# A change to a kernel

A Trainium2 kernel in raw Bass. Each change is traced through the code before it is run; then its result is given, and at the end why.

## The inputs

The reference program's inputs, by name, type and shape:

~~~text
dense_ctx: float32 [1024, 16]
ids: int32 [1024, 32]
tbl_0: float32 [12500, 16]
tbl_1: float32 [1250, 16]
tbl_2: float32 [12500, 16]
tbl_3: float32 [125000, 16]
tbl_4: float32 [12500, 16]
tbl_5: float32 [1250, 16]
tbl_6: float32 [1250, 16]
tbl_7: float32 [1000, 16]
tbl_8: float32 [1000, 16]
tbl_9: float32 [1250, 16]
tbl_10: float32 [12500, 16]
tbl_11: float32 [12500, 16]
tbl_12: float32 [125000, 16]
tbl_13: float32 [125000, 16]
tbl_14: float32 [1250, 16]
tbl_15: float32 [12500, 16]
tbl_16: float32 [12500, 16]
tbl_17: float32 [125000, 16]
tbl_18: float32 [1250, 16]
tbl_19: float32 [1000, 16]
tbl_20: float32 [1000, 16]
tbl_21: float32 [125000, 16]
tbl_22: float32 [125000, 16]
tbl_23: float32 [125000, 16]
tbl_24: float32 [125000, 16]
tbl_25: float32 [1000, 16]
tbl_26: float32 [12500, 16]
tbl_27: float32 [125000, 16]
tbl_28: float32 [12500, 16]
tbl_29: float32 [1250, 16]
tbl_30: float32 [125000, 16]
tbl_31: float32 [1000, 16]
W_top1: float32 [208, 512]
b_top1: float32 [512]
W_top2: float32 [512, 256]
b_top2: float32 [256]
W_top3: float32 [256, 1]
L0_rec_W0: float32 [32, 32, 64]
L0_rec_W1: float32 [32, 64, 64]
L0_rec_W2: float32 [32, 64, 64]
~~~

## The kernel

This version passes the check below.

~~~python
from contextlib import ExitStack
from itertools import islice
import concourse.bass as bass
from concourse import mybir
F32 = mybir.dt.float32
I32 = mybir.dt.int32
ALU = mybir.AluOpType
ACT = mybir.ActivationFunctionType
AX_X = mybir.AxisListType.X
P = 128
BATCH = 1024
FIELDS = 32
DIM = 16
MAPS = 64
DENSE = 16
HID1, HID2 = 512, 256
ROWS = [12500, 1250, 12500, 125000, 12500, 1250, 1250, 1000, 1000, 1250, 12500, 12500, 125000, 125000, 1250,
        12500, 12500, 125000, 1250, 1000, 1000, 125000, 125000, 125000, 125000, 1000, 12500, 125000, 12500,
        1250, 125000, 1000]
COLS = BATCH * DIM
HALF = 512
PAIR = 2 * HALF
ROWS_OF = [32, 32] + [64] * 15
STEPS = len(ROWS_OF)
FIRST_ROW = [sum(ROWS_OF[:s]) for s in range(STEPS + 1)]
QUART = P // FIELDS
GATHERS_OF = [n // QUART for n in ROWS_OF]
GATHERS = max(GATHERS_OF)
TILES = FIELDS * MAPS // P
SHIFT = [13, 14, 15, 16] + list(range(1, 13))
LOW = 4
GROUP = 2
BLOCK = 2 * PAIR
X0_ROWS = FIELDS + max(SHIFT)
RING_COLUMNS = 24 * PAIR
RING = 4
POOL_RING = 4
POOL_OF = {0: (0, 0), 1: (0, 0), 2: (2, 3), STEPS - 2: (5, 4), STEPS - 1: (5, 4)}
POOL_COUNT = [POOL_OF.get(s, (3, 3)) for s in range(STEPS)]
POOL_BEFORE = {0: [], 2: [3, 5], 3: [2, 3, 5], 4: [2, 3, 4, 5], 5: [2, 3, 4, 5, 5]}
GATHERED_FIRST = 54
GATHERS_AFTER = {1: [1, 1, 8], 2: [1, 1, 4]}
MORE_GATHERS = {(2, 1): [1, 9]}
AHEAD = {0: (12, 16)}
def width(s):
    return DIM * ROWS_OF[s]
def half(s):
    return width(s) // 2
def pool_tiles(s, l):
    return list(range(TILES - POOL_COUNT[s][l - 1], TILES)) if l else []
def groups_of(s, l):
    tiles = list(range(TILES - POOL_COUNT[s][l - 1])) if l else list(range(LOW))
    return [tiles[i:i + GROUP] for i in range(0, len(tiles), GROUP)]
STAGES = [(0, 0)] + [x for s in range(STEPS) for x in ((s, 1), (s + 1, 0), (s, 2)) if x[0] < STEPS]
NUMBER = {x: n for n, x in enumerate(STAGES)}
def before(x):
    return sum(len(groups_of(*y)) for y in STAGES[:NUMBER[x]])
def after(x):
    return before(x) + len(groups_of(*x))
def pool_before(x):
    return sum(len(pool_tiles(*y)) for y in STAGES[:NUMBER[x]])
def pool_after(x):
    return pool_before(x) + len(pool_tiles(*x))
LAST = STEPS - 1
CHUNKS = [(0, 5), (5, 9), (9, 13), (13, 16), (16, 17)]
FINAL = len(CHUNKS) - 1
FIRST_A, FIRST_B, SECOND_A, SECOND_B, THIRD = range(5)
PIECES = {}
for c, (_, end) in enumerate(CHUNKS[:FINAL]):
    for piece in (FIRST_A, FIRST_B, SECOND_A, SECOND_B, THIRD):
        PIECES.setdefault(end + min(piece, CHUNKS[c + 1][1] - end - 1), []).append((c, piece))
CHUNK_ROWS = [FIRST_ROW[end] - FIRST_ROW[a] for a, end in CHUNKS]
CHUNK_B = max(CHUNK_ROWS)
def runs(c):
    a, end = CHUNKS[c]
    cuts = [a] + [s for s in range(a + 1, end) if ROWS_OF[s] != ROWS_OF[s - 1]] + [end]
    return list(zip(cuts, cuts[1:]))
def inputs_after(c):
    return sum(2 * 3 * len(runs(i)) for i in range(c + 1)) - (2 if c == FINAL else 0)
H1_TILES, H2_TILES = HID1 // P, HID2 // P
SIGNALS_OF_CHUNK = 5
PIECES_OF_CHUNK = H1_TILES + H2_TILES + 1
def taken_before(s):
    return sum(2 if piece in (FIRST_A, FIRST_B) else 1 for i in range(s) for _, piece in PIECES.get(i, []))
def summed2_after(s):
    return FIRST_ROW[min(s + 1, LAST)] // 2 + (1 if s == LAST else 0)
def copies_after(s, l):
    return 4 * sum(1 for i in range(s + 1) if pool_tiles(i, l + 1))
def first_column(s, j):
    return TILES * DIM * FIRST_ROW[s] + width(s) * j
def tile_columns(s, j, count=1):
    at = first_column(s, j) % RING_COLUMNS
    return slice(at, at + width(s) * count)
def moved(s):
    return BLOCK // width(s)
def landed(s, j):
    return 16 * sum(1 for i in range(s % 2, s + 1, 2) if TILES // moved(i) > j // moved(s))
def last_in_place(s, j):
    a = first_column(s, j) - RING_COLUMNS
    found = [(i, t) for i in range(s + 1) for t in range(TILES)
             if a < first_column(i, t) + width(i) and first_column(i, t) < a + BLOCK]
    by_pool = [x for x in found if x[1] in pool_tiles(x[0], 2)]
    by_vector = [x for x in found if x not in by_pool]
    return by_vector[-1:], by_pool[-1:]
def rows_at(s):
    return X0_ROWS * DIM * FIRST_ROW[s]
def cin_tower_kernel(nc, table, ids, id_offset, dense_t, w0_a, w0_b, w0_sq, w1, w2,
                     wt1_a, wt1_b, bt1, wt2, bt2, wt3, x0_rows, out):
    with ExitStack() as ctx:
        def sb(name, shape, dt=F32):
            return ctx.enter_context(nc.sbuf_tensor(name, shape, dt))
        def psum(name, shape):
            return ctx.enter_context(nc.psum_tensor(name, shape, F32))
        def sem(name):
            return ctx.enter_context(nc.semaphore(name))
        ids_sb = sb("ids_sb", [P, BATCH // QUART], I32)
        off_sb = sb("off_sb", [P, 1], I32)
        row_sb = sb("row_sb", [P, BATCH // QUART], I32)
        emb = sb("emb", [P, 2, GATHERS * DIM])
        w0s_sb = sb("w0s_sb", [P, LOW, MAPS])
        wsq_sb = sb("wsq_sb", [P, MAPS])
        w1_sb = sb("w1_sb", [P, TILES, MAPS])
        w2_sb = sb("w2_sb", [P, TILES, MAPS])
        x0g = sb("x0g", [P, PAIR])
        x0bc = sb("x0bc", [P, RING_COLUMNS])
        prod = sb("prod", [P, RING, GROUP, PAIR])
        squares = sb("squares", [P, PAIR])
        pool_prod = sb("pool_prod", [P, POOL_RING, PAIR])
        x1_sb = sb("x1_sb", [P, PAIR])
        x2_sb = sb("x2_sb", [P, PAIR])
        relu = sb("relu", [P, 3, HALF])
        z = sb("z", [P, 3, BATCH // 2])
        zt_a = sb("zt_a", [P, CHUNK_B])
        zt_b = sb("zt_b", [MAPS + DENSE, BATCH])
        wt1a_sb = sb("wt1a_sb", [P, HID1])
        wt1b_sb = sb("wt1b_sb", [MAPS + DENSE, HID1])
        wt2_sb = sb("wt2_sb", [P, H1_TILES, HID2])
        h1 = sb("h1", [P, H1_TILES, CHUNK_B])
        h2 = sb("h2", [P, H2_TILES, CHUNK_B])
        y_sb = sb("y_sb", [1, CHUNK_B])
        wt3_sb = sb("wt3_sb", [P, HID2 // P])
        bt1_sb = sb("bt1_sb", [P, HID1 // P])
        bt2_sb = sb("bt2_sb", [P, HID2 // P])
        w0a_in = pool_prod[:, 0, 0:LOW * MAPS].rearrange("p (t k) -> p t k", k=MAPS)
        w0b_in = pool_prod[:, 1, 0:LOW * MAPS].rearrange("p (t k) -> p t k", k=MAPS)
        wsq_in = pool_prod[:, 2, 0:MAPS]
        y_ps = [psum(f"y{i}_ps", [P, HALF]) for i in range(2)]
        x1_ps = psum("x1_ps", [P, 2, HALF])
        x2_ps = psum("x2_ps", [P, 2, HALF])
        x0g_ps = psum("x0g_ps", [P, 2, HALF])
        final_ps = [x0g_ps[:, 0, :], x0g_ps[:, 1, :], x1_ps[:, 0, :], x1_ps[:, 1, :]]
        ids_in = sem("ids_in")
        weights_in = sem("weights_in")
        mlp_in = sem("mlp_in")
        rows_done = sem("rows_done")
        gathered = [sem(f"gathered{i}") for i in range(2)]
        scratch_out = [sem(f"scratch_out{i}") for i in range(2)]
        x0g_in = sem("x0g_in")
        bc_in = [[sem(f"bc_in{i}_{g}") for g in range(TILES // GROUP)] for i in range(2)]
        w0_ready = sem("w0_ready")
        x0g_placed = sem("x0g_placed")
        squared = sem("squared")
        squares_used = sem("squares_used")
        products = sem("products")
        products_used = sem("products_used")
        pool_products = sem("pool_products")
        pool_products_used = sem("pool_products_used")
        spread_done = [sem(f"spread{l}_done") for l in range(2)]
        copied = [sem(f"copied{l}") for l in range(2)]
        relu_done = [sem(f"relu{l}_done") for l in range(3)]
        summed = [sem(f"summed{l}") for l in range(3)]
        zt_ready = sem("zt_ready")
        zt_last = sem("zt_last")
        mlp_mm = sem("mlp_mm")
        mlp_act = sem("mlp_act")
        stored = sem("stored")
        def y_bank(x):
            return y_ps[NUMBER[x] % 2]
        block = ctx.enter_context(nc.Block())
        @block.sync
        def _(sp):
            def store_rows(s):
                turn, c = s % 2, DIM * GATHERS_OF[s]
                sp.wait_ge(gathered[turn], 16 * sum(GATHERS_OF[turn:s + 1:2]))
                for a, b in ((0, FIELDS), (FIELDS, X0_ROWS)):
                    rows = bass.AP(x0_rows.tensor, rows_at(s) + a * width(s), [[c, QUART * (b - a)], [1, c]])
                    sp.dma_start(rows, emb[0:QUART * (b - a), turn, 0:c]).then_inc(scratch_out[turn], 16)
            def load_x0g(s):
                sp.wait_ge(scratch_out[s % 2], 32 * (s // 2 + 1))
                if s > 0:
                    sp.wait_ge(x0g_placed, s)
                    sp.wait_ge(squared, s)
                rows = bass.AP(x0_rows.tensor, rows_at(s),
                               [[width(s), FIELDS], [QUART * width(s), QUART], [1, width(s)]])
                sp.dma_start(x0g[:, 0:width(s)], rows).then_inc(x0g_in, 16)
            def wait_free(s, j):
                by_vector, by_pool = last_in_place(s, j)
                for i, t in by_vector:
                    sp.wait_ge(products, before((i, 2)) + t // GROUP + 1)
                for i, t in by_pool:
                    sp.wait_ge(pool_products, pool_before((i, 2)) + pool_tiles(i, 2).index(t) + 1)
            def load_tiles(s):
                store_at, load_at = AHEAD.get(s, (TILES, TILES))
                for j in range(0, TILES + 1, moved(s)):
                    if s + 1 < STEPS:
                        if j == store_at:
                            store_rows(s + 1)
                        if j == load_at:
                            load_x0g(s + 1)
                    if j == TILES:
                        break
                    wait_free(s, j)
                    rows = bass.AP(x0_rows.tensor, rows_at(s) + SHIFT[j] * width(s),
                                   [[width(s), FIELDS], [0, QUART], [1, BLOCK]])
                    sp.dma_start(x0bc[:, tile_columns(s, j, moved(s))], rows
                                 ).then_inc(bc_in[s % 2][j // moved(s)], 16)
            sp.dma_start(ids_sb[:], ids).then_inc(ids_in, 16)
            sp.dma_start(off_sb[:], id_offset).then_inc(ids_in, 16)
            for dst, src in ((w0a_in, w0_a), (w0b_in, w0_b), (wsq_in, w0_sq), (w1_sb[:], w1), (w2_sb[:], w2)):
                sp.dma_start(dst, src).then_inc(weights_in, 16)
            store_rows(0)
            load_x0g(0)
            for s in range(STEPS):
                load_tiles(s)
                for dst, src in {2: ((wt1a_sb[:], wt1_a),),
                                 3: ((wt1b_sb[:], wt1_b), (wt3_sb[:], wt3), (bt1_sb[:], bt1), (bt2_sb[:], bt2)),
                                 4: ((wt2_sb[:], wt2), (zt_b[MAPS:, :], dense_t))}.get(s, ()):
                    sp.dma_start(dst, src).then_inc(mlp_in, 16)
            sp.wait_ge(stored, 16 * len(CHUNKS))
        @block.gpsimd
        def _(pool):
            all_gathers = iter([(s, n) for s in range(STEPS) for n in range(GATHERS_OF[s])])
            def gather(count):
                for s, n in islice(all_gathers, count):
                    turn, at = s % 2, FIRST_ROW[s] // QUART + n
                    if n == 0 and s >= 2:
                        pool.wait_ge(scratch_out[turn], 32 * (s // 2))
                    pool.indirect_dma_start(emb[:, turn, DIM * n:DIM * (n + 1)], None, table,
                                            bass.IndirectOffsetOnAxis(row_sb[:, at:at + 1], 0)
                                            ).then_inc(gathered[turn], 16)
            def layer(s, l, x):
                if not pool_tiles(s, l):
                    return
                gathers = MORE_GATHERS.get((s, l), GATHERS_AFTER[l])
                pool.wait_ge(copied[l - 1], copies_after(s, l - 1))
                for k, j in enumerate(pool_tiles(s, l)):
                    pool.wait_ge(bc_in[s % 2][j // moved(s)], landed(s, j))
                    n = pool_before((s, l)) + k
                    if n >= POOL_RING:
                        pool.wait_ge(pool_products_used, n - POOL_RING + 1)
                    pool.tensor_tensor(pool_prod[:, n % POOL_RING, 0:width(s)], x0bc[:, tile_columns(s, j)],
                                       x[:, 0:width(s)], ALU.mult).then_inc(pool_products, 1)
                    if k < len(gathers):
                        gather(gathers[k])
            pool.wait_ge(ids_in, 32)
            for cols in (slice(0, GATHERS_OF[0]), slice(GATHERS_OF[0], BATCH // QUART)):
                pool.tensor_tensor(row_sb[:, cols], ids_sb[:, cols],
                                   off_sb[:].to_broadcast([P, cols.stop - cols.start]), ALU.add).then_inc(rows_done, 1)
            pool.wait_ge(rows_done, 1)
            gather(GATHERS_OF[0])
            pool.wait_ge(rows_done, 2)
            gather(GATHERED_FIRST - GATHERS_OF[0])
            pool.wait_ge(w0_ready, 2)
            for s in range(STEPS):
                layer(s, 1, x1_sb)
                layer(s, 2, x2_sb)
        @block.vector
        def _(dve):
            def product(s, n, group, x, h=None):
                if n >= RING and h != 1:
                    dve.wait_ge(products_used, n - RING + 1)
                count = len(group)
                halves = slice(0, 2) if h is None else slice(h, h + 1)
                tiles = x0bc[:, tile_columns(s, group[0], count)].rearrange("p (t c) -> p t c", t=count)
                out, left = (t.rearrange("p t (h c) -> p t h c", h=2)[:, :, halves, :]
                             for t in (prod[:, n % RING, 0:count, 0:width(s)], tiles))
                right = x[:, halves, 0:half(s)].unsqueeze(1).to_broadcast(list(left.shape))
                made = dve.tensor_tensor(out, left, right, ALU.mult)
                if h != 0:
                    made.then_inc(products, 1)
            def layer0(s):
                dve.wait_ge(x0g_placed, s + 1)
                for g, group in enumerate(groups_of(s, 0)):
                    dve.wait_ge(bc_in[s % 2][group[0] // moved(s)], landed(s, group[0]))
                    product(s, before((s, 0)) + g, group, x0g_ps)
            def layer(s, l, x):
                for g, group in enumerate(groups_of(s, l)):
                    if l == 1:
                        dve.wait_ge(bc_in[s % 2][group[0] // moved(s)], landed(s, group[0]))
                    n = before((s, l)) + g
                    if g == 0:
                        for h in range(2):
                            dve.wait_ge(spread_done[l - 1], 4 * s + 2 * h + 2)
                            product(s, n, group, x, h)
                    else:
                        product(s, n, group, x)
            def sums(s, l):
                if l == 2:
                    dve.wait_ge(relu_done[2], summed2_after(LAST))
                else:
                    dve.wait_ge(relu_done[l], s + 1)
                dve.tensor_reduce(z[:, l, FIRST_ROW[s] // 2:FIRST_ROW[s + 1] // 2],
                                  relu[:, l, 0:half(s)].rearrange("p (b d) -> p b d", d=DIM), AX_X,
                                  ALU.add).then_inc(summed[l], 1)
            def last_input():
                dve.wait_ge(summed[2], 1)
                for h in range(2):
                    rows = ROWS_OF[LAST] // 2
                    at = FIRST_ROW[LAST] + rows * h
                    dve.tensor_copy(zt_b[0:MAPS, at:at + rows],
                                    z[MAPS * h:MAPS * (h + 1), 2, FIRST_ROW[LAST] // 2:]).then_inc(zt_last, 1)
            dve.wait_ge(weights_in, 16 * 5)
            dve.tensor_tensor(w0s_sb[:], w0a_in, w0b_in, ALU.add).then_inc(w0_ready, 1)
            dve.tensor_scalar(wsq_sb[:], wsq_in, 1.0 / QUART, None, ALU.mult).then_inc(w0_ready, 1)
            layer0(0)
            for s in range(STEPS):
                layer(s, 1, x1_ps)
                if s < LAST:
                    layer0(s + 1)
                sums(s, 0)
                layer(s, 2, x2_ps)
                sums(s, 1)
            sums(LAST, 2)
            last_input()
        @block.scalar
        def _(act):
            def place_x0g(s):
                act.wait_ge(x0g_in, 16 * (s + 1))
                if s > 0:
                    act.wait_ge(products, after((s - 1, 0)))
                taken = taken_before(s - 1)
                if taken > 0:
                    act.wait_ge(mlp_act, taken)
                act.activation(x0g_ps[:, :, 0:half(s)], x0g[:, 0:width(s)].rearrange("p (h c) -> p h c", h=2),
                               ACT.Copy).then_inc(x0g_placed, 1)
            def square(s):
                if s > 0:
                    act.wait_ge(squares_used, s)
                act.activation(squares[:, 0:width(s)], x0g[:, 0:width(s)], ACT.Square).then_inc(squared, 1)
            def finish(s, l, x=None, x_sb=None):
                ps = y_bank((s, l))
                act.wait_ge(products_used, after((s, l)))
                if x is not None:
                    for h in range(2):
                        for copy in range(2):
                            act.activation(x[MAPS * copy:MAPS * (copy + 1), h, 0:half(s)],
                                           ps[MAPS * h:MAPS * (h + 1), 0:half(s)], ACT.Relu
                                           ).then_inc(spread_done[l], 1)
                if l == 2 and s < LAST:
                    for b in range(ROWS_OF[s] // 2):
                        cols, at = slice(DIM * b, DIM * (b + 1)), FIRST_ROW[s] // 2 + b
                        act.activation(relu[:, l, cols], ps[:, cols], ACT.Relu,
                                       accum_out=z[:, l, at:at + 1]).then_inc(relu_done[l], 1)
                    return
                if s > 0 and l < 2:
                    act.wait_ge(summed[l], s)
                act.activation(relu[:, l, 0:half(s)], ps[:, 0:half(s)], ACT.Relu).then_inc(relu_done[l], 1)
                if x is not None and pool_tiles(s, l + 1):
                    act.wait_ge(relu_done[l], s + 1)
                    for h in range(2):
                        for copy in range(2):
                            act.activation(x_sb[MAPS * copy:MAPS * (copy + 1), half(s) * h:half(s) * (h + 1)],
                                           relu[MAPS * h:MAPS * (h + 1), l, 0:half(s)], ACT.Copy
                                           ).then_inc(copied[l], 1)
            def mlp_input(c, layers):
                first = FIRST_ROW[CHUNKS[c][0]]
                for l in layers:
                    if l == 2:
                        act.wait_ge(relu_done[2], summed2_after(CHUNKS[c][1] - 1))
                    else:
                        act.wait_ge(summed[l], CHUNKS[c][1])
                    for a, end in runs(c):
                        rows = slice(FIRST_ROW[a], FIRST_ROW[end])
                        dst = zt_b[0:MAPS, rows] if l == 2 else (
                            zt_a[MAPS * l:MAPS * (l + 1), rows.start - first:rows.stop - first])
                        dst = dst.rearrange("p (s h b) -> p s h b", s=end - a, h=2)
                        for h in range(2):
                            src = z[MAPS * h:MAPS * (h + 1), l, rows.start // 2:rows.stop // 2]
                            act.activation(dst[:, :, h, :], src.rearrange("p (s b) -> p s b", s=end - a),
                                           ACT.Copy).then_inc(zt_ready, 1)
            def hidden1(c, j, signal, ps):
                act.wait_ge(mlp_mm, SIGNALS_OF_CHUNK * c + signal)
                act.activation(h1[:, j, 0:CHUNK_ROWS[c]], ps, ACT.Relu, bias=bt1_sb[:, j:j + 1]).then_inc(mlp_act, 1)
            def hidden2(c, j, signal, ps):
                act.wait_ge(mlp_mm, SIGNALS_OF_CHUNK * c + signal)
                act.activation(h2[:, j, 0:CHUNK_ROWS[c]], ps, ACT.Relu, bias=bt2_sb[:, j:j + 1]).then_inc(mlp_act, 1)
            def output(c, signal, ps):
                n, first = CHUNK_ROWS[c], FIRST_ROW[CHUNKS[c][0]]
                act.wait_ge(mlp_mm, SIGNALS_OF_CHUNK * c + signal)
                if c > 0:
                    act.wait_ge(stored, 16 * c)
                act.activation(y_sb[:, 0:n], ps, ACT.Copy).then_inc(mlp_act, 1)
                act.wait_ge(mlp_act, PIECES_OF_CHUNK * (c + 1))
                act.dma_start(out[first:first + n, :].rearrange("b o -> o b"), y_sb[:, 0:n]).then_inc(stored, 16)
            def take(c, piece):
                n = CHUNK_ROWS[c]
                if piece in (FIRST_A, FIRST_B):
                    for j in range(2):
                        hidden1(c, 2 * piece + j, piece + 1, x0g_ps[:, piece, CHUNK_B * j:CHUNK_B * j + n])
                elif piece in (SECOND_A, SECOND_B):
                    j = piece - SECOND_A
                    hidden2(c, j, piece + 1, x0g_ps[:, j, 0:n])
                else:
                    output(c, piece + 1, x0g_ps[0:1, 1, 0:n])
            def last_chunk():
                n = CHUNK_ROWS[FINAL]
                for j in range(H1_TILES):
                    hidden1(FINAL, j, j + 1, final_ps[j][:, 0:n])
                for j in range(H2_TILES):
                    hidden2(FINAL, j, H1_TILES + j + 1, final_ps[j][:, 0:n])
                output(FINAL, H1_TILES + H2_TILES + 1, final_ps[2][0:1, 0:n])
            place_x0g(0)
            square(0)
            finish(0, 0, x1_ps, x1_sb)
            for s in range(STEPS):
                for c, piece in PIECES.get(s, []):
                    if piece == FIRST_A:
                        mlp_input(c, range(3))
                if s < LAST:
                    place_x0g(s + 1)
                    square(s + 1)
                finish(s, 1, x2_ps, x2_sb)
                if s < LAST:
                    finish(s + 1, 0, x1_ps, x1_sb)
                for c, piece in PIECES.get(s, []):
                    take(c, piece)
                if s == LAST:
                    mlp_input(FINAL, range(2))
                finish(s, 2)
            last_chunk()
        @block.tensor
        def _(pe):
            def contract(s, ps, w, moving, first, final):
                for h in range(2):
                    made = pe.matmul(ps[MAPS * h:MAPS * (h + 1), 0:half(s)], w,
                                     moving[:, half(s) * h:half(s) * (h + 1)], start=first, stop=final)
                return made
            def wait_bank(x):
                n = NUMBER[x]
                if n >= 2:
                    s, l = STAGES[n - 2]
                    pe.wait_ge(relu_done[l], summed2_after(s) if l == 2 else s + 1)
            def keep_going(x, count):
                for _ in range(count):
                    pe.matmul(y_bank(x)[0:MAPS, :], w1_sb[:, 0, :], w2_sb[:, 0:HALF // MAPS, :], start=True, stop=True)
            def layer0(s):
                wait_bank((s, 0))
                ps = y_bank((s, 0))
                pe.wait_ge(squared, s + 1)
                contract(s, ps, wsq_sb[:], squares[:], True, False).then_inc(squares_used, 1)
                groups = groups_of(s, 0)
                for g, group in enumerate(groups):
                    n = before((s, 0)) + g
                    pe.wait_ge(products, n + 1)
                    for i, t in enumerate(group):
                        made = contract(s, ps, w0s_sb[:, t, :], prod[:, n % RING, i, :], False, t == LOW - 1)
                    made.then_inc(products_used, 1)
            def layer(s, l, w, between={}):
                wait_bank((s, l))
                ps = y_bank((s, l))
                groups, tiles = groups_of(s, l), pool_tiles(s, l)
                for g, group in enumerate(groups):
                    for c, piece in between.get(g, []):
                        mlp(c, piece)
                    for k, t in enumerate(tiles):
                        if POOL_BEFORE[len(tiles)][k] == g:
                            n = pool_before((s, l)) + k
                            pe.wait_ge(pool_products, n + 1)
                            contract(s, ps, w[:, t, :], pool_prod[:, n % POOL_RING, :], False,
                                     False).then_inc(pool_products_used, 1)
                    n = before((s, l)) + g
                    pe.wait_ge(products, n + 1)
                    last = g == len(groups) - 1
                    for i, t in enumerate(group):
                        made = contract(s, ps, w[:, t, :], prod[:, n % RING, i, :], g == i == 0,
                                        last and i == len(group) - 1)
                    made.then_inc(products_used, 1)
            def mlp(c, piece):
                n, first = CHUNK_ROWS[c], FIRST_ROW[CHUNKS[c][0]]
                if piece in (FIRST_A, FIRST_B):
                    if piece == FIRST_A:
                        pe.wait_ge(zt_ready, inputs_after(c))
                        if c > 0:
                            pe.wait_ge(mlp_act, PIECES_OF_CHUNK * c)
                    for j in range(2):
                        ps = x0g_ps[:, piece, CHUNK_B * j:CHUNK_B * j + n]
                        out_f = slice(P * (2 * piece + j), P * (2 * piece + j + 1))
                        pe.matmul(ps, wt1a_sb[:, out_f], zt_a[:, 0:n], start=True, stop=False)
                        made = pe.matmul(ps, wt1b_sb[:, out_f], zt_b[:, first:first + n], start=False, stop=True)
                elif piece in (SECOND_A, SECOND_B):
                    j = piece - SECOND_A
                    pe.wait_ge(mlp_act, PIECES_OF_CHUNK * c + H1_TILES)
                    for k in range(H1_TILES):
                        made = pe.matmul(x0g_ps[:, j, 0:n], wt2_sb[:, k, P * j:P * (j + 1)],
                                         h1[:, k, 0:n], start=k == 0, stop=k == H1_TILES - 1)
                else:
                    pe.wait_ge(mlp_act, PIECES_OF_CHUNK * c + H1_TILES + H2_TILES)
                    for k in range(H2_TILES):
                        made = pe.matmul(x0g_ps[0:1, 1, 0:n], wt3_sb[:, k:k + 1], h2[:, k, 0:n], start=k == 0,
                                         stop=k == H2_TILES - 1)
                made.then_inc(mlp_mm, 1)
            def last_chunk():
                n, b = ROWS_OF[LAST], slice(FIRST_ROW[LAST], BATCH)
                pe.wait_ge(zt_ready, inputs_after(FINAL))
                pe.wait_ge(mlp_act, PIECES_OF_CHUNK * FINAL)
                for j in range(H1_TILES):
                    pe.matmul(final_ps[j][:, 0:n], wt1a_sb[:, P * j:P * (j + 1)], zt_a[:, 0:n], start=True, stop=False)
                pe.wait_ge(zt_last, 2)
                for j in range(H1_TILES):
                    pe.matmul(final_ps[j][:, 0:n], wt1b_sb[:, P * j:P * (j + 1)], zt_b[:, b], start=False,
                              stop=True).then_inc(mlp_mm, 1)
                pe.wait_ge(mlp_act, PIECES_OF_CHUNK * FINAL + H1_TILES)
                for j in range(H2_TILES):
                    for k in range(H1_TILES):
                        made = pe.matmul(final_ps[j][:, 0:n], wt2_sb[:, k, P * j:P * (j + 1)], h1[:, k, 0:n],
                                         start=k == 0, stop=k == H1_TILES - 1)
                    made.then_inc(mlp_mm, 1)
                pe.wait_ge(mlp_act, PIECES_OF_CHUNK * FINAL + H1_TILES + H2_TILES)
                for k in range(H2_TILES):
                    made = pe.matmul(final_ps[2][0:1, 0:n], wt3_sb[:, k:k + 1], h2[:, k, 0:n], start=k == 0,
                                     stop=k == H2_TILES - 1)
                made.then_inc(mlp_mm, 1)
            pe.wait_ge(weights_in, 16 * 5)
            pe.wait_ge(w0_ready, 2)
            pe.wait_ge(scratch_out[0], 32)
            keep_going((0, 0), 5)
            layer0(0)
            keep_going((0, 1), 2)
            for s in range(STEPS):
                layer(s, 1, w1_sb)
                if s < LAST:
                    layer0(s + 1)
                between = {}
                for c, piece in PIECES.get(s, []):
                    if c == piece == 0:
                        pe.wait_ge(mlp_in, 16 * 7)
                    if piece == THIRD:
                        between.setdefault(4, []).append((c, piece))
                    elif piece in (SECOND_A, SECOND_B) and (c, FIRST_B) in PIECES[s]:
                        between.setdefault(2, []).append((c, piece))
                    else:
                        mlp(c, piece)
                layer(s, 2, w2_sb, between)
            last_chunk()
def kernel(**inputs):
    import numpy as np
    import concourse.bacc as bacc
    from concourse.bass_utils import run_bass_kernel_spmd
    get = {k: np.asarray(v) for k, v in inputs.items()}
    w0 = get["L0_rec_W0"]
    p = np.arange(P)[:, None]
    left = (p // QUART + np.array(SHIFT)[None, :]) % FIELDS
    maps = np.broadcast_to(p % MAPS, left.shape)
    right = np.broadcast_to((p // QUART + QUART * (p % QUART)) % FIELDS, left.shape)
    low, other = left[:, :LOW], right[:, :LOW]
    twice = (low - other) % FIELDS == FIELDS // 2
    offsets = np.concatenate([[0], np.cumsum(ROWS)[:-1]]).astype(np.int32)
    arrays = {
        "table": np.concatenate([get[f"tbl_{f}"] for f in range(FIELDS)], axis=0),
        "ids": np.concatenate([get["ids"].T[:, FIRST_ROW[s]:FIRST_ROW[s + 1]].reshape(P, -1) for s in range(STEPS)],
                              axis=1),
        "id_offset": np.repeat(offsets, QUART)[:, None],
        "dense_t": get["dense_ctx"].T,
        "w0_a": w0[low, other],
        "w0_b": np.where(twice[:, :, None], np.zeros_like(w0[0, 0]), w0[other, low]),
        "w0_sq": w0[right[:, 0], right[:, 0]],
        "w1": get["L0_rec_W1"][left, maps],
        "w2": get["L0_rec_W2"][left, maps],
        "wt1_a": get["W_top1"][0:P],
        "wt1_b": get["W_top1"][P:],
        "bt1": get["b_top1"].reshape(HID1 // P, P).T,
        "wt2": get["W_top2"].reshape(HID1 // P, P, HID2).transpose(1, 0, 2),
        "bt2": get["b_top2"].reshape(HID2 // P, P).T,
        "wt3": get["W_top3"].reshape(HID2 // P, P).T,
    }
    arrays = {k: np.ascontiguousarray(a) for k, a in arrays.items()}
    nc = bacc.Bacc("TRN2", target_bir_lowering=False, num_devices=1)
    args = [nc.dram_tensor(k, a.shape, mybir.dt.from_np(a.dtype), kind="ExternalInput").ap()
            for k, a in arrays.items()]
    x0_rows = nc.dram_tensor("x0_rows", [X0_ROWS * COLS], F32, kind="Internal").ap()
    out = nc.dram_tensor("out", [BATCH, 1], F32, kind="ExternalOutput").ap()
    cin_tower_kernel(nc, *args, x0_rows, out)
    r = run_bass_kernel_spmd(nc, [arrays], core_ids=[0])
    return r.results[0]["out"]
~~~

## The check

Each version is built for the chip and then run in the instruction-level simulator with its race detector on. The run must end, and the outputs must be finite and agree with the reference within bounds. A version can fail by a data race, a semaphore race, a deadlock, NaN or inf, wrong values, a read of memory that it has not written, or a refusal by the build. The simulator fills memory that was never written with NaN and refuses most reads of bytes that still belong to an earlier tile.

## Change 1, to the kernel above

~~~diff
--- before.py
+++ after.py
@@ -82,10 +82,8 @@
 PIECES_OF_CHUNK = H1_TILES + H2_TILES + 1
 def taken_before(s):
     return sum(2 if piece in (FIRST_A, FIRST_B) else 1 for i in range(s) for _, piece in PIECES.get(i, []))
-def summed2_after(s):
-    return FIRST_ROW[min(s + 1, LAST)] // 2 + (1 if s == LAST else 0)
 def copies_after(s, l):
-    return 4 * sum(1 for i in range(s + 1) if pool_tiles(i, l + 1))
+    return sum(1 for i in range(s + 1) if pool_tiles(i, l + 1))
 def first_column(s, j):
     return TILES * DIM * FIRST_ROW[s] + width(s) * j
 def tile_columns(s, j, count=1):
@@ -129,6 +127,7 @@
         x1_sb = sb("x1_sb", [P, PAIR])
         x2_sb = sb("x2_sb", [P, PAIR])
         relu = sb("relu", [P, 3, HALF])
+        spare = sb("spare", [P, HALF])
         z = sb("z", [P, 3, BATCH // 2])
         zt_a = sb("zt_a", [P, CHUNK_B])
         zt_b = sb("zt_b", [MAPS + DENSE, BATCH])
@@ -169,6 +168,7 @@
         copied = [sem(f"copied{l}") for l in range(2)]
         relu_done = [sem(f"relu{l}_done") for l in range(3)]
         summed = [sem(f"summed{l}") for l in range(3)]
+        act_summed1 = sem("act_summed1")
         zt_ready = sem("zt_ready")
         zt_last = sem("zt_last")
         mlp_mm = sem("mlp_mm")
@@ -290,15 +290,12 @@
                     n = before((s, l)) + g
                     if g == 0:
                         for h in range(2):
-                            dve.wait_ge(spread_done[l - 1], 4 * s + 2 * h + 2)
+                            dve.wait_ge(spread_done[l - 1], 2 * s + h + 1)
                             product(s, n, group, x, h)
                     else:
                         product(s, n, group, x)
             def sums(s, l):
-                if l == 2:
-                    dve.wait_ge(relu_done[2], summed2_after(LAST))
-                else:
-                    dve.wait_ge(relu_done[l], s + 1)
+                dve.wait_ge(relu_done[l], s + 1)
                 dve.tensor_reduce(z[:, l, FIRST_ROW[s] // 2:FIRST_ROW[s + 1] // 2],
                                   relu[:, l, 0:half(s)].rearrange("p (b d) -> p b d", d=DIM), AX_X,
                                   ALU.add).then_inc(summed[l], 1)
@@ -319,7 +316,6 @@
                     layer0(s + 1)
                 sums(s, 0)
                 layer(s, 2, x2_ps)
-                sums(s, 1)
             sums(LAST, 2)
             last_input()
         @block.scalar
@@ -343,30 +339,40 @@
                 if x is not None:
                     for h in range(2):
                         for copy in range(2):
-                            act.activation(x[MAPS * copy:MAPS * (copy + 1), h, 0:half(s)],
-                                           ps[MAPS * h:MAPS * (h + 1), 0:half(s)], ACT.Relu
-                                           ).then_inc(spread_done[l], 1)
+                            made = act.activation(x[MAPS * copy:MAPS * (copy + 1), h, 0:half(s)],
+                                                  ps[MAPS * h:MAPS * (h + 1), 0:half(s)], ACT.Relu)
+                        made.then_inc(spread_done[l], 1)
                 if l == 2 and s < LAST:
                     for b in range(ROWS_OF[s] // 2):
                         cols, at = slice(DIM * b, DIM * (b + 1)), FIRST_ROW[s] // 2 + b
-                        act.activation(relu[:, l, cols], ps[:, cols], ACT.Relu,
-                                       accum_out=z[:, l, at:at + 1]).then_inc(relu_done[l], 1)
+                        made = act.activation(relu[:, l, cols], ps[:, cols], ACT.Relu, accum_out=z[:, l, at:at + 1])
+                    made.then_inc(relu_done[l], 1)
                     return
-                if s > 0 and l < 2:
+                if s > 0 and l == 0:
                     act.wait_ge(summed[l], s)
+                if s > 0 and l == 1:
+                    act.wait_ge(act_summed1, s)
                 act.activation(relu[:, l, 0:half(s)], ps[:, 0:half(s)], ACT.Relu).then_inc(relu_done[l], 1)
                 if x is not None and pool_tiles(s, l + 1):
                     act.wait_ge(relu_done[l], s + 1)
                     for h in range(2):
                         for copy in range(2):
-                            act.activation(x_sb[MAPS * copy:MAPS * (copy + 1), half(s) * h:half(s) * (h + 1)],
-                                           relu[MAPS * h:MAPS * (h + 1), l, 0:half(s)], ACT.Copy
-                                           ).then_inc(copied[l], 1)
+                            made = act.activation(x_sb[MAPS * copy:MAPS * (copy + 1), half(s) * h:half(s) * (h + 1)],
+                                                  relu[MAPS * h:MAPS * (h + 1), l, 0:half(s)], ACT.Copy)
+                    made.then_inc(copied[l], 1)
+            def sums1(s):
+                act.wait_ge(relu_done[1], s + 1)
+                for b in range(ROWS_OF[s] // 2):
+                    cols, at = slice(DIM * b, DIM * (b + 1)), FIRST_ROW[s] // 2 + b
+                    made = act.activation(spare[:, cols], relu[:, 1, cols], ACT.Copy, accum_out=z[:, 1, at:at + 1])
+                made.then_inc(act_summed1, 1)
             def mlp_input(c, layers):
                 first = FIRST_ROW[CHUNKS[c][0]]
                 for l in layers:
                     if l == 2:
-                        act.wait_ge(relu_done[2], summed2_after(CHUNKS[c][1] - 1))
+                        act.wait_ge(relu_done[2], CHUNKS[c][1])
+                    elif l == 1:
+                        act.wait_ge(act_summed1, CHUNKS[c][1])
                     else:
                         act.wait_ge(summed[l], CHUNKS[c][1])
                     for a, end in runs(c):
@@ -424,6 +430,7 @@
                     finish(s + 1, 0, x1_ps, x1_sb)
                 for c, piece in PIECES.get(s, []):
                     take(c, piece)
+                sums1(s)
                 if s == LAST:
                     mlp_input(FINAL, range(2))
                 finish(s, 2)
@@ -439,7 +446,7 @@
                 n = NUMBER[x]
                 if n >= 2:
                     s, l = STAGES[n - 2]
-                    pe.wait_ge(relu_done[l], summed2_after(s) if l == 2 else s + 1)
+                    pe.wait_ge(relu_done[l], s + 1)
             def keep_going(x, count):
                 for _ in range(count):
                     pe.matmul(y_bank(x)[0:MAPS, :], w1_sb[:, 0, :], w2_sb[:, 0:HALF // MAPS, :], start=True, stop=True)
~~~

### Trace

**Step 1. Hunks in order.**
- `summed2_after` is removed and `copies_after` loses its factor 4 (`relu_done[2]`, `copied`).
- New SBUF tensor `spare` [128, 512] fp32; new semaphore `act_summed1`.
- DVE `layer`: waits `spread_done[l-1]` at `2*s+h+1` instead of `4*s+2*h+2`.
- DVE `sums`: one form, `relu_done[l] >= s+1`; the call `sums(s, 1)` is removed.
- ACT `finish`: spread, layer-2 accumulation and copy loops increment once, on the last instruction of each batch. The `l == 1` reuse wait moves to `act_summed1`.
- New ACT `sums1(s)`: reads `relu[:,1]`, writes `spare` and `z[:,1]`.
- `mlp_input` waits `relu_done[2]` at the chunk end, and `act_summed1` for `l == 1`.
- `sums1(s)` is called before `finish(s, 2)`.
- PE `wait_bank`: `s+1` for every layer.

**Step 2. Space.** Bytes per partition before the change:
- ids 1024, off 4, row 1024, emb 2048, w0s 1024, wsq 256, w1 and w2 8192: 13572.
- x0g 4096, x0bc 98304, prod 32768, squares 4096, pool_prod 16384: 169220.
- x1_sb and x2_sb 8192, relu 6144, z 6144: 189700.
- zt_a 1024 (`CHUNK_B` = 256), zt_b 4096, wt1a and wt1b 4096, wt2 4096: 203012.
- h1 4096, h2 2048, y 1024, wt3, bt1 and bt2 32: 210212.

With `spare` 2048 the total is 212260. The Trainium skill gives about 208 KiB usable, so about 600 bytes remain. Rounding the four tiny tensors to 32 bytes would add 92 and leave about 500. It fits, narrowly. PSUM stays at 2 + 6 = 8 banks.

**Step 3. `spread_done`.** `made.then_inc(spread_done[l], 1)` stands in the `h` loop after the `copy` loop, so two increments per `finish`. At s=0: 1 after half 0, 2 after half 1; DVE waits 1 and 2. At s=8: 17 and 18. At s=16: 33 and 34, and the total is 34.

Does the increment on copy 1 cover copy 0? Both are ACTIVATEs on ScalarE, which the skill calls a strict FIFO queue, with an engine-attached increment firing at completion of its instruction. Issue order alone would not be enough. The page on the GPSIMD cores says that those cores run ahead of each other; ACT has no such split, and its one pipeline passes elements in sequence. The checked DVE code already leans on such an order: `product` with h=0 has no increment and PE reads both halves after the h=1 increment. For ACT the same property must hold, and the skill does not state completion order for it in so many words. This is a residual risk.

**Step 4. `copied`.** `made.then_inc(copied[l], 1)` stands after both loops: one per step that has pool tiles. Steps 0 and 1 have none. For l=0, step 2 gives 1, step 8 gives 7 and step 16 gives 15, the same as `copies_after`. The copies read `relu[:,l]` after `act.wait_ge(relu_done[l], s + 1)`. Overwriting `x1_sb` in `finish(s+1,0)` follows `products_used >= after((s+1,0))`; PE reaches that only after the pool products of (s,1), so the earlier pool reads have ended.

**Step 5. `relu_done[2]`.** For s<16 there is one increment after the `b` loop. At s=16 the branch is skipped and the whole-width ACTIVATE increments, total 17.
- Chunk 0 at s=5 waits 5, reached by steps 0..4. Chunk 3 at s=16 waits 16.
- `sums(LAST, 2)` waits 17.
- PE: (2,0) is number 5, so n-2 = 3 is (0,2) and the wait is 1. The last stage (16,2) looks two back to (15,2) and waits 16.

Can `relu[:,2]` be rewritten by ACT early? `finish(1,2)` waits for PE products of (1,2), which PE does after (2,0), whose bank wait needed `relu_done[2] >= 1`. At the end, (16,2) waited 16. Closed by `wait_bank`.

**Step 6. `sums1`.** `relu[:,1]` is written in `finish(s,1)` and `act.wait_ge(relu_done[1], s + 1)` separates the read from that write on the same engine. `accum_out=z[:, 1, at:at + 1]` covers b = 0..15 for s=0 (32 rows) and 0..31 for 64 rows; `at` starts at 0, 16, 32, and at 480 for s=16, ending at 511. Each sum spans 16 columns, what the reduction produced. Copy with an SBUF input, SBUF output and accumulator is legal on ScalarE; the form matches the layer-2 line. Every slot of `z[:,1]` is written.

Is `spare` overwritten unordered? Between `sums1(s-1)` and `sums1(s)` stands `finish(s,1)` with `act.wait_ge(act_summed1, s)`: 1 at s=1, 8 at s=8, 16 at s=16. That also guards the rewrite of `relu[:,1]`. Nothing reads `spare`.

**Step 7. Reads of `z[:,1]`.** `mlp_input` waits `act_summed1` at 5, 9, 13 and 16 at the heads of steps 5, 9, 13 and 16, after `sums1` of the preceding step. For FINAL it waits 17, and `sums1(16)` stands immediately before it. The wait can be met. Other uses of `summed[1]` are gone: `finish` uses `summed[l]` only for l==0 and `last_input` uses `summed[2]`.

**Step 8. Waits gone with DVE `sums(s,1)`.** Only `relu_done[1] >= s+1` went. What did it order? DVE's next work writes `prod` slots, guarded by `products_used`, and reads `x1_ps` after `spread_done[0]`. ACT rewrites `x2_ps` in `finish(s+1,1)` only after PE consumed the (s+1,1) products, which DVE made after its (s,2) reads. `x0g_ps` is rewritten after `products >= after((s-1,0))`. `relu[:,1]` is no longer a DVE read at all. Nothing hung on that wait.

**Step 9. Bank conflicts.** At l=1 or 2, DVE's h=0 product reads bank 0 of x1 or x2 while ACT writes bank 1: different banks. The half-0 increment follows both copies, so ACT has left bank 0. PE reuses a y bank after the last reader, `relu_done`, since the spreads precede the relu. `sums1` touches SBUF only.

**Step 10. Progress.** `sums1` waits only on an ACT increment already queued, so no cycle appears. DVE runs with fewer waits. `finish(s+1,0)` waits `summed[0] >= s+1`, which DVE posts after `layer0(s+1)`; that needs nothing from `sums1`. Each counter has one incrementing engine, and its thresholds are ordered prefixes.

**Step 11. Weighing.** All recounted thresholds match their increments. The riskiest new accesses are the uncounted early ACTIVATEs of each batch, chiefly the `z[:,1]` accumulations. The line `made.then_inc(act_summed1, 1)` on the last in-order ACTIVATE, with `act.wait_ge(act_summed1, CHUNKS[c][1])`, closes them. The space margin of about 0.6 KiB is the second risk. The forecast is a pass.

Verdict before the run: it passes the check (chance of passing: 86 in 100).

### Result

The version passed the check. It also gave the right result on a Trainium2 chip.

## Why change 1 passed

A near version failed with a data race:

~~~text
RaceCondition: Single-core race (core 0)
READ(relu) without proper synchronization with prior op WRITE(relu) which is Activation instruction #14, but this READ is only synchronized with Activation instructions through #9.
Prior Instruction I-2420 : ACT Activation out=[dt.float32@relu_set+512:[[1536, 128], [1, 256]]] in=[dt.float32@y1_ps_set:[[512, 128], [1, 256]], 0, 1, 0] func=ActivationFunctionType.Relu  update:S[relu1_done]++1
Current Instruction I-2428 : ACT Activation out=[dt.float32@spare_set:[[512, 128], [1, 16]], dt.float32@z_set+512:[[1536, 128], [1, 1]]] in=[dt.float32@relu_set+512:[[1536, 128], [1, 16]], 0, 1, 0] func=ActivationFunctionType.Copy 
~~~

From that version to this one:

~~~diff
--- before.py
+++ after.py
@@ -362,4 +362,5 @@
                     made.then_inc(copied[l], 1)
             def sums1(s):
+                act.wait_ge(relu_done[1], s + 1)
                 for b in range(ROWS_OF[s] // 2):
                     cols, at = slice(DIM * b, DIM * (b + 1)), FIRST_ROW[s] // 2 + b
~~~

The easiest place to break is the new read-after-write on the Activation engine. `finish(s, 1)` writes `relu[:, 1]` with an increment of `relu_done[1]`, and `sums1(s)` reads it back on the same engine. `act.wait_ge(relu_done[1], s + 1)` at the top of `sums1` orders the two. Before the change DVE did this read under its own `relu_done` wait.

The near version lacks exactly that line. Its message names I-2420, the 256-column Relu at `relu_set+512`, and I-2428, a 16-column Copy into `spare_set` and `z_set+512`: s=0, b=0. Counted from the code, ACT instructions 1 to 9 are `place_x0g(0)`, `square(0)`, five in `finish(0, 0)`, `place_x0g(1)` and `square(1)`. Four spreads make 10 to 13 and the Relu is 14. "Through #9" likely comes from PE's `squared` wait in `layer0(1)`, passed on by `products_used` in `finish(1, 0)`.

The rule comes from the message: program order on ACT does not order a read behind a write. The reuse direction is kept by `act.wait_ge(act_summed1, s)`, and `mlp_input` waits for `CHUNKS[c][1]` on `act_summed1`. The batched increments sit on the last instruction of each batch, and every threshold was rescaled with them.

The trace in hindsight. The forecast was right. Step 6 decided it: it names the `relu_done[1]` wait as what separates the write from the same-engine read, which is the pair in the near version's message. Step 11 ranks the uncounted early ACTIVATEs as riskiest and does not repeat that wait, though step 6 had closed it. The byte total 212260, the counts 34, 15 and 17, and the stage look-back from (16, 2) to (15, 2) all recount. The result settles the space margin of step 2, and for the checker the doubt in step 3 whether one increment on the last ACTIVATE covers the earlier ones. The chip run agreed in value. The near version on a chip: not run.

To carry over. When a reduction moves onto the engine that wrote its input, check that the reader still waits on the writer's semaphore, since the checker does not take same-engine program order for a read-after-write. When increments are batched, recount every threshold and confirm that the increment sits on the batch's last instruction.
